# A change to a kernel

A Trainium2 kernel in raw Bass. Each change is traced through the code before it is run; then its result is given, and at the end why.

## The inputs

The reference program's inputs, by name, type and shape:

~~~text
x: float32 [16, 128, 128]
cond_1024: float32 [16, 128]
fside_BxSx3_0: float32 [16, 128, 3]
L0_cond_norm1_w: float32 [128]
L0_cond_qkv_w: float32 [384, 128]
L0_cond_q_norm_w: float32 [8]
L0_cond_k_norm_w: float32 [8]
L0_cond_proj_w: float32 [128, 128]
L0_cond_proj_b: float32 [128]
L0_cond_norm2_w: float32 [128]
L0_cond_w1: float32 [341, 128]
L0_cond_w3: float32 [341, 128]
L0_cond_w2: float32 [128, 341]
L0_cond_ada_w: float32 [768, 128]
L0_cond_ada_b: float32 [768]
L1_cond_norm_g: float32 [128]
L1_cond_norm_b: float32 [128]
L1_cond_Wq: float32 [128, 128]
L1_cond_bq: float32 [128]
L1_cond_Wk: float32 [128, 128]
L1_cond_bk: float32 [128]
L1_cond_Wv: float32 [128, 128]
L1_cond_bv: float32 [128]
L1_cond_emb_W: float32 [128, 256]
L1_cond_emb_b: float32 [256]
L1_cond_sn_g: float32 [128]
L1_cond_sn_b: float32 [128]
L1_cond_out_W: float32 [128, 128]
L1_cond_out_b: float32 [128]
~~~

## The kernel

This version passes the check below. Parts that the changes do not touch are left out, as marked.

~~~python
import math
import numpy as np
import concourse.bass as bass
from concourse import mybir
from concourse.alu_op_type import AluOpType as ALU
from contextlib import ExitStack
F32 = mybir.dt.float32
BF16 = mybir.dt.bfloat16
I32 = mybir.dt.int32
ACT = mybir.ActivationFunctionType
X_AXIS = mybir.AxisListType.X
B, T, D = 16, 128, 128
H = 16
DH = D // H
ROPE = DH // 6 * 6
AXES = ROPE // 2
FFN = int(2 * (4 * D) / 3)
FC = -(-FFN // 128)
LAST = FFN - (FC - 1) * 128
UNIT = 2
U = B // UNIT
PARTS3 = 3
ROWS3 = 32 * PARTS3
PADDED = 16
ROUNDS = 2
NC = 4
VSTEP = 32
VSIDE = 272
VCOLS = 544
NKB, NVP, NXS, NQK = 4, 8, 4, 4
EPS0, EPS1 = 1e-6, 1e-5
SCALE = DH ** -0.5
MAGIC = 0x5F3759DF
ROUND = 1.5 * 2.0 ** 23
TWO_PI_A = 6.28125
TWO_PI_B = float(np.float32(round((2 * math.pi - TWO_PI_A) * 2 ** 21) / 2 ** 21))
TWO_PI_C = 2 * math.pi - TWO_PI_A - TWO_PI_B
PI_BELOW = 3.1415925
A1, S1, G1, GB1, A2, S2, G2, A3, S3, NMOD = range(10)
R_ADA, R_N1, R_PB, R_N2, R_NG, R_NB, R_BK, R_EB, R_SG, R_SB, NROW = 0, 6, 7, 8, 9, 10, 11, 12, 14, 15, 16
FIRST_ROWS = 7
HEAD_B, MID_B, EARLY = 4, 8, 2
FIFTH6, FIVE4, THREE2 = -5.0 / 3.0, 1.25, 1.5
FRONT_B = 6
TBL = 4 * DH
LAST_A, LAST_POOL = B + 2, B - 4
CD_STEPS = U + 9
def is_seq(b):
    return not isinstance(b, int) or 0 <= b < B
def wait(eng, sem, value):
    if not isinstance(value, int) or value > 0:
        eng.wait_ge(sem, value)
def at(t, k):
    return isinstance(t, int) and t == k
def is_unit(u):
    return not isinstance(u, int) or 0 <= u < U
def dit_then_linear_attention(nc, x, cond, pos, norm1_w, qkv_w, q_norm_w, k_norm_w, proj_w, proj_b,
                              norm2_w, w1, w3, w2, ada_w, ada_b, norm_g, norm_b, Wq, bq, Wk, bk, Wv,
                              bv, emb_W, emb_b, sn_g, sn_b, out_W, out_b, out):
    ctx = ExitStack()
    with ctx:
        def sb(name, shape, dt=F32):
            return ctx.enter_context(nc.sbuf_tensor(name, shape, dt))
        def sem(name):
            return ctx.enter_context(nc.semaphore(name))
        ident = sb("ident", [128, 128])
        ones = sb("ones", [1, 128])
        blocks = sb("blocks", [128, 128])
        windows = sb("windows", [128, 2, 8])
        pmask = sb("pmask", [128, 2])
        rowmask = sb("rowmask", [128, 1])
        xin = sb("xin", [128, B, D])
        cond_n = sb("cond_n", [B, D])
        params_a = sb("params_a", [FIRST_ROWS, D])
        params_b = sb("params_b", [NROW - FIRST_ROWS, D])
        bqv = sb("bqv", [1, 3 * D])
        posn = sb("posn", [128, B * AXES])
        qkw = sb("qkw", [128, 2, DH])
        qkw_row = sb("qkw_row", [1, 2 * DH])
        qkv_n = sb("qkv_n", [128, 3, D])
        proj_n = sb("proj_n", [128, D])
        w1_n = sb("w1_n", [128, FC, D])
        w3_n = sb("w3_n", [128, FC, D])
        w2_n = sb("w2_n", [128, FC * 128])
        ada_n = sb("ada_n", [128, 6, D])
        emb_n = sb("emb_n", [128, 2 * D])
        lin_n = sb("lin_n", [128, 3, D])
        outw_n = sb("outw_n", [128, D])
        adaT = sb("adaT", [128, 6 * D])
        qkvT = sb("qkvT", [128, 3 * D])
        projT = sb("projT", [128, D])
        w1T = sb("w1T", [128, FC * 128])
        w3T = sb("w3T", [128, FC * 128])
        w2T = sb("w2T", [128, FC, D])
        lin = sb("lin", [128, 3, D])
        outw = sb("outw", [128, D])
        nbb = sb("nbb", [128, 128])
        bias_qvo = sb("bias_qvo", [128, 3 * D])
        bias_high = sb("bias_high", [128, 3 * D], BF16)
        bias_mid = sb("bias_mid", [128, 3 * D], BF16)
        bias_rest = sb("bias_rest", [128, 3 * D])
        bias_parts = sb("bias_parts", [ROWS3, 3 * D], BF16)
        share = sb("share", [ROWS3, 128], BF16)
        centre = sb("centre", [128, 128])
        linc = sb("linc", [128, 3, D])
        minus_half = sb("minus_half", [128, MID_B])
        gate = sb("gate", [128, B, D])
        bias_k = sb("bias_k", [128, 1])
        par = sb("par", [128, NROW])
        condT = sb("condT", [128, B])
        csilu = sb("csilu", [128, B])
        ctanh = sb("ctanh", [128, B])
        modr = sb("modr", [128, 6, B])
        embr = sb("embr", [128, 2, B])
        mods = sb("mods", [128, B, NMOD])
        ang = sb("ang", [128, 3, B * AXES])
        sincos = sb("sincos", [128, 3, B, AXES])
        turns = sb("turns", [128, B * AXES])
        rope = sb("rope", [128, B, TBL])
        res = sb("res", [128, B, D])
        big = res
        ms = sb("ms", [128, B])
        rstd_x = sb("rstd_x", [128, B])
        def many(name, count, *shape):
            return [sb(f"{name}{p}", [128, *shape]) for p in range(count)]
        xs = many("xs", NXS, D)
        hT = many("hT", 2, T)
        qk = many("qk", NQK, 2 * H, DH)
        sq = many("sq", 2, 2 * H, DH)
        nms = many("nms", 2, 2, 2 * H)
        ns = many("ns", 2, 2, 2 * H)
        ny = many("ny", 2, 2, 2 * H)
        nt = sb("nt", [128, 2, 2 * H])
        nw = sb("nw", [128, 2, 2 * H])
        nt_early = sb("nt_early", [128, 2, 2 * H])
        nw_early = sb("nw_early", [128, 2, 2 * H])
        three_halves = sb("three_halves", [128, 2, 2 * H])
        partner = many("partner", 2, 2 * H, ROPE)
        rot = many("rot", 2, 2 * H, DH)
        qkpad = many("qkpad", NKB, 2, H, PADDED)
        kBD = many("kBD", NKB, 2, 2, T)
        qTs = many("qTs", 2, 2, T)
        qTm = many("qTm", 2, 2, T)
        probs = many("probs", NC, 2, 2, T)
        vpad = many("vpad", NVP, VCOLS)
        oT4 = sb("oT4", [128, 2 * T])
        rsum = sb("rsum", [128, H])
        o = sb("o", [128, H, DH])
        oT = sb("oT", [128, T])
        pr = sb("pr", [128, T])
        x1 = sb("x1", [128, B, D])
        def two(name, *shape):
            return [sb(f"{name}{p}", [128, *shape]) for p in range(2)]
        rstd1 = sb("rstd1", [128, B])
        squares1 = sb("squares1", [128, B, 2])
        spread1 = sb("spread1", [128, B])
        ms1 = sb("ms1", [128, B])
        xs2 = two("xs2", UNIT, D)
        hT2 = two("hT2", UNIT, T)
        th = [sb(f"th{c}", [128, UNIT * T]) for c in range(FC)]
        yg = [sb(f"yg{c}", [128, UNIT * T]) for c in range(FC)]
        ff = [sb(f"ff{c}", [128, UNIT * T]) for c in range(FC)]
        fg = sb("fg", [128, UNIT, T])
        x2 = sb("x2", [128, B, D])
        bn = sb("bn", [128, B, 6])
        bn2 = sb("bn2", [128, B, 6])
        mv2 = sb("mv2", [128, B, 2])
        var2 = sb("var2", [128, B])
        rstd2 = sb("rstd2", [128, B])
        xs3 = two("xs3", UNIT, D)
        hT3 = two("hT3", UNIT, T)
        kmax = sb("kmax", [128, UNIT])
        knb = two("knb", UNIT)
# ... lines 174 to 181 left out
        qrec = two("qrec", UNIT, H)
        nmr3 = sb("nmr3", [128, B])
        qxT = two("qxT", UNIT, T)
        cx = two("cx", UNIT, D)
        y = sb("y", [128, B, D])
        bn3 = sb("bn3", [128, B, 6])
        mv3 = sb("mv3", [128, B, 2])
        var3 = sb("var3", [128, B])
        rstd3 = sb("rstd3", [128, B])
        xs4 = two("xs4", UNIT, D)
        hT4 = two("hT4", UNIT, T)
        th4 = two("th4", UNIT * T)
        hs = two("hs", UNIT * T)
        gated = two("gated", UNIT, D)
        bank = [ctx.enter_context(nc.psum_tensor(f"bank{i}", [128, 512], F32)) for i in range(8)]
        S_BANK, E_BANK, T_BANK, P_BANK, O_BANK, W_BANK = (0, 1), (2, 3), 4, 5, 6, 7
        GU_BANK, F_BANK, FT_BANK, X_BANK = (0, 1, 4), 2, 3, 7
        XC_BANK, QV_BANK, K_BANK, KT_BANK, CTX_BANK, QT_BANK, Y_BANK, XD_BANK, OUT_BANK = 7, 5, 6, 0, 1, 4, 2, 3, 0
# ... lines 200 to 284 left out
        c_xs = sem("c_xs")
        c_xsT = sem("c_xsT")
        c_hT = sem("c_hT")
        c_qv = sem("c_qv")
        c_k = sem("c_k")
# ... lines 290 to 302 left out
        c_ctx = sem("c_ctx")
        c_krec = sem("c_krec")
        c_cx = sem("c_cx")
        c_yp = sem("c_yp")
        c_y = sem("c_y")
        c_bn = sem("c_bn")
        c_mv = sem("c_mv")
        d_var = sem("d_var")
        d_rstd = sem("d_rstd")
        d_nmr = sem("d_nmr")
        d_xs = sem("d_xs")
        d_xsT = sem("d_xsT")
        d_hT = sem("d_hT")
        d_th = sem("d_th")
        d_hs = sem("d_hs")
        d_op = sem("d_op")
        d_gated = sem("d_gated")
        ld_gate = sem("ld_gate")
        NEWT, SEED, EARLY_NEWT = 10, 3, 7
        N_FIRST, N_SMALL, N_W, N_REST = 16 * 3, 16 * 8, 16 * 5, 16 * 8
        N_CONSTS = 10
        N_ROPE, N_ROPE_V = 8, 4
        P_COND, P_ADA1, P_MOD, P_QKV, P_ADA, P_MODS, P_PAR, P_W1, P_W3, P_W2, P_BIAS, P_LIN = range(1, 13)
        A_SQUARE, A_QKV, A_MID, A_SIN, A_ADA, A_W1, A_W3, A_TANH, A_DONE, A_SQUARES, A_OUTW = 1, 2, 3, 4, 5, 6, 7, 8, 10, 18, 19
        V_COND, V_ADA1, V_MS, V_MOD, V_QKW, V_ANG, V_MSMID, V_MODR, V_MODS, V_LIN, V_BIAS, V_DONE = (
            2, 3, 5, 8, 9, 18, 20, 22, 27, 31, 37, 38)
        block = ctx.enter_context(nc.Block())
        def heads(tile):
            return tile.rearrange("p (s h) d -> p s h d", s=2)
        def table(b, kind):
            return rope[:, b, 2 * DH * kind:2 * DH * (kind + 1)].rearrange("p (s d) -> p s d", s=2)
        def rope_part(eng, q, s, sm):
            own, other = s * DH, 2 * DH + s * DH
            for k in range(2):
                w_own = qkw[:, s:s + 1, k:ROPE:2].to_broadcast([128, B, AXES])
                w_other = qkw[:, s:s + 1, 1 - k:ROPE:2].to_broadcast([128, B, AXES])
                q.tensor_tensor(rope[:, :, own + k:own + ROPE:2], sincos[:, 1, :, :], w_own, ALU.mult).then_inc(sm, 1)
                signed = sincos[:, 0, :, :] if k else sincos[:, 2, :, :]
                q.tensor_tensor(rope[:, :, other + k:other + ROPE:2], signed, w_other, ALU.mult).then_inc(sm, 1)
        def score_bank(b, r, i):
            return bank[(E_BANK if b < EARLY and r == 1 else S_BANK)[i]]
        def scored(b, r, i):
            if b < EARLY:
                return ((s_s0, s_s1), (h_s0, h_s1))[r][i], b + 1
            return (s_s0, s_s1)[i], ROUNDS * b + r - 1
        def front_bank(b):
            return bank[O_BANK if b < FRONT_B and b % 2 else W_BANK]
        def pair(u):
            return slice(u * UNIT, (u + 1) * UNIT)
        def dyn_pair(u):
            return bass.ds(u * UNIT, UNIT)
        def flat(t_):
            return t_[:, :, :].rearrange("p u t -> p (u t)")
        def column(u, j, col):
            return mods[:, bass.ds(u * UNIT + j, 1), col:col + 1].rearrange("p a f -> p (a f)")
        def c_range():
            return range(CD_STEPS)
        def blocks_gpsimd(g):
            q = nc.gpsimd
            def wide(t_, u):
                return t_[:, pair(u)].unsqueeze(2).to_broadcast([128, UNIT, D])
            def split_biases():
                g.wait_ge(pv_v, V_BIAS)
                q.tensor_copy(bias_high[:, :], bias_qvo[:, :]).then_inc(c_bias, 1)
                g.wait_ge(c_bias, 1)
                q.tensor_tensor(bias_rest[:, :], bias_qvo[:, :], bias_high[:, :], ALU.subtract).then_inc(c_bias, 1)
                g.wait_ge(c_bias, 2)
                q.tensor_copy(bias_mid[:, :], bias_rest[:, :]).then_inc(c_bias, 1)
                q.tensor_copy(bias_parts[0:32, :], bias_high[0:32, :]).then_inc(c_bias, 1)
                g.wait_ge(c_bias, 4)
                q.tensor_copy(bias_parts[32:64, :], bias_mid[32:64, :]).then_inc(c_bias, 1)
                g.wait_ge(c_bias, 5)
                q.tensor_tensor(bias_parts[64:96, :], bias_rest[64:96, :], bias_mid[64:96, :], ALU.subtract).then_inc(c_bias, 1)
                g.wait_ge(c_bias, 6)
            def rms1(u):
                n, cols = 6 * u, pair(u)
                g.wait_ge(s_bn, UNIT * u + UNIT)
                q.tensor_tensor(squares1[:, cols, :], bn[:, cols, 1:6:3], bn[:, cols, 1:6:3], ALU.mult).then_inc(b_ms, 1)
                q.tensor_tensor(spread1[:, cols], bn[:, cols, 2], bn[:, cols, 5], ALU.add).then_inc(b_ms, 1)
                g.wait_ge(b_ms, n + 1)
                q.tensor_tensor(ms1[:, cols], squares1[:, cols, 0], squares1[:, cols, 1], ALU.add).then_inc(b_ms, 1)
                g.wait_ge(b_ms, n + 2)
                q.tensor_scalar(spread1[:, cols], spread1[:, cols], 1.0 / D, EPS0, ALU.mult, ALU.add).then_inc(b_ms, 1)
                g.wait_ge(b_ms, n + 3)
                q.tensor_scalar(ms1[:, cols], ms1[:, cols], 0.5, 0.0, ALU.mult, ALU.add).then_inc(b_ms, 1)
                g.wait_ge(b_ms, n + 5)
                q.tensor_tensor(ms1[:, cols], ms1[:, cols], spread1[:, cols], ALU.add).then_inc(b_ms, 1)
                g.wait_ge(b_ms, n + 6)
                q.tensor_tensor(rstd1[:, cols], ms1[:, cols], minus_half[:, 0:UNIT], ALU.pow).then_inc(b_rstd, 1)
            def std(u, ready, mv, var, added, rstd, made):
                g.wait_ge(ready, u + 1)
                q.tensor_scalar(var[:, pair(u)], mv[:, pair(u), 1], 1.0, EPS1, ALU.mult, ALU.add).then_inc(added, 1)
                g.wait_ge(added, u + 1)
                q.tensor_tensor(rstd[:, pair(u)], var[:, pair(u)], minus_half[:, 0:UNIT], ALU.pow).then_inc(made, 1)
            def std2(u):
                if is_unit(u):
                    std(u, b_mv, mv2, var2, c_var, rstd2, c_rstd)
            for u in range(U):
                if u == 2:
                    split_biases()
                rms1(u)
                g.wait_ge(b_rstd, u + 1)
                wait(g, b_xsT, u - 1)
                q.tensor_tensor(xs2[u % 2][:, :, :], x1[:, pair(u), :], wide(rstd1, u), ALU.mult).then_inc(b_xs, 1)
                std2(u - 4)
            std2(U - 4)
            std2(U - 3)
            for t in c_range():
                if t == 1:
                    std2(U - 2)
                if t == 2:
                    std2(U - 1)
                u = t - 3
                if is_unit(u):
                    g.wait_ge(c_qmax, u + 1)
                    wait(g, c_qe, u - 1)
                    q.tensor_tensor(qs[u % 2][:, :, :, :], qvb[u % 2][:, :, 0:D].rearrange("p u (h d) -> p u h d", d=DH),
                                    qmax[u % 2][:, :, :].unsqueeze(3).to_broadcast([128, UNIT, H, DH]), ALU.subtract).then_inc(c_qs, 1)
                u = t - 8
                if is_unit(u):
                    g.wait_ge(d_gated, u + 1)
                    q.tensor_tensor(res[:, pair(u), :], gated[u % 2][:, :, :], x2[:, pair(u), :], ALU.add).then_inc(s_res, 1)
                u = t - 5
                if is_unit(u):
                    g.wait_ge(c_mv, u + 1)
                    q.tensor_scalar(nmr3[:, pair(u)], mv3[:, pair(u), 0], -1.0, 0.0, ALU.mult, ALU.add)
                    std(u, c_mv, mv3, var3, d_var, rstd3, d_rstd)
                    g.wait_ge(d_rstd, u + 1)
                    q.tensor_tensor(nmr3[:, pair(u)], nmr3[:, pair(u)], rstd3[:, pair(u)], ALU.mult).then_inc(d_nmr, 1)
                u = t
                if is_unit(u):
                    g.wait_ge(c_rstd, u + 1)
                    wait(g, c_xsT, u - 1)
                    q.tensor_tensor(xs3[u % 2][:, :, :], x2[:, pair(u), :], wide(rstd2, u), ALU.mult).then_inc(c_xs, 1)
        def blocks_scalar(a, start=None):
            q = nc.scalar
            def modulated(dst, u, p, src, shift, scale):
                for j in range(UNIT):
                    last = q.activation(dst[p][:, j, :], src[:, j * T:(j + 1) * T], ACT.Identity,
                                        bias=column(u, j, shift), scale=column(u, j, scale))
                return last
            def tanh(t, c):
                u = t + 1
                if is_unit(u):
                    a.wait_ge(b_gu, FC * u + c + 1)
                    wait(a, b_y, FC * (u - 1) + c + 1)
                    q.activation(th[c][:, :], bank[GU_BANK[c]][:, 0:UNIT * T], ACT.Tanh, scale=0.5).then_inc(b_th, 1)
            def b_first(t):
                tanh(t, 0)
            def b_input(t, p):
                if is_unit(t + 2):
                    a.wait_ge(b_xsT, t + 3)
                    wait(a, b_gu, FC * (t + 1))
                    modulated(hT2, t + 2, p, bank[X_BANK], S2, A2).then_inc(b_hT, 1)
            def b_rest(t):
                tanh(t, 1)
                tanh(t, 2)
            def b_step(t, p):
                b_first(t)
                b_input(t, p)
                b_rest(t)
            if start is None:
                return b_first, b_input, b_rest
            for t in range(start, U):
                b_step(t, t % 2)
            a.wait_ge(pv_v, V_BIAS)
            for t in c_range():
                u = t - 2
                if is_unit(u):
                    a.wait_ge(c_nb, u + 1)
                    wait(a, c_kxTp, u - 1)
                    for j in range(UNIT):
                        last = q.activation(kx[u % 2][:, j, :], bank[K_BANK][:, j * T:(j + 1) * T], ACT.Exp,
                                            bias=knb[u % 2][:, j:j + 1])
                    last.then_inc(c_kx, 1)
                u = t - 1
                if is_unit(u):
                    a.wait_ge(c_qv, u + 1)
                    wait(a, c_qmax, u - 1)
                    wait(a, c_qs, u - 1)
                    wait(a, c_ctx, u - 1)
                    q.activation(qvb[u % 2][:, :, 0:2 * D], bank[QV_BANK][:, :].rearrange("p (u f) -> p u f", f=2 * D),
                                 ACT.Copy).then_inc(c_qvb, 1)
                u = t - 3
                if is_unit(u):
                    a.wait_ge(c_qxTp, u + 1)
                    wait(a, c_yp, u - 1)
                    q.activation(flat(qxT[u % 2]), bank[QT_BANK][:, 0:UNIT * T], ACT.Copy).then_inc(c_qxT, 1)
                u = t - 2
                if is_unit(u):
                    a.wait_ge(c_qs, u + 1)
                    wait(a, c_qsum, u - 1)
                    wait(a, c_qxTp, u - 1)
                    q.activation(qe[u % 2][:, :, :, :].rearrange("p u h d -> p (u h d)"),
                                 qs[u % 2][:, :, :, :].rearrange("p u h d -> p (u h d)"), ACT.Exp).then_inc(c_qe, 1)
                u = t - 5
                if is_unit(u):
                    a.wait_ge(d_xsT, u + 1)
                    wait(a, d_hs, u - 1)
                    modulated(hT4, u, u % 2, bank[XD_BANK], S3, A3).then_inc(d_hT, 1)
                    a.wait_ge(d_hT, u + 1)
                    q.activation(th4[u % 2][:, :], flat(hT4[u % 2]), ACT.Tanh, scale=0.5).then_inc(d_th, 1)
                u = t - 2
                if is_unit(u):
                    a.wait_ge(c_kxTp, u + 1)
                    wait(a, c_ctx, u - 1)
                    q.activation(flat(kxT[u % 2]), bank[KT_BANK][:, 0:UNIT * D], ACT.Copy).then_inc(c_kxT, 1)
                u = t - 4
                if is_unit(u):
                    a.wait_ge(d_nmr, u + 1)
                    wait(a, d_xsT, u - 1)
                    for j in range(UNIT):
                        last = q.activation(xs4[u % 2][:, j, :], y[:, UNIT * u + j, :], ACT.Identity,
                                            bias=nmr3[:, UNIT * u + j:UNIT * u + j + 1], scale=rstd3[:, UNIT * u + j:UNIT * u + j + 1])
                    last.then_inc(d_xs, 1)
        def blocks_vector(v, start=None):
            q = nc.vector
            def gate_(t, c):
                u = t + 1
                if is_unit(u):
                    v.wait_ge(b_th, FC * u + c + 1)
                    q.scalar_tensor_tensor(yg[c][:, :], th[c][:, :], 1.0, bank[GU_BANK[c]][:, 0:UNIT * T], ALU.add,
                                           ALU.mult).then_inc(b_y, 1)
            def gated_(t, c):
                u = t + 1
                if is_unit(u):
                    v.wait_ge(b_y, FC * u + c + 1)
                    wait(v, b_fm, u)
                    q.tensor_tensor(ff[c][:, :], bank[GU_BANK[c]][:, UNIT * T:], yg[c][:, :], ALU.mult).then_inc(b_ff, 1)
            def b_fed(t):
                if is_unit(t):
                    v.wait_ge(b_fm, t + 1)
                    wait(v, b_fgT, t)
                    q.tensor_tensor(fg[:, :, :], bank[F_BANK][:, 0:UNIT * T].rearrange("p (u t) -> p u t", t=T),
                                    mods[:, dyn_pair(t), G2:G2 + 1].to_broadcast([128, UNIT, T]), ALU.mult).then_inc(b_fg, 1)
            def b_first(t):
                gate_(t, 0)
            def b_rest(t):
                gated_(t, 0)
                gate_(t, 1)
                gated_(t, 1)
                gate_(t, 2)
                if is_unit(t):
                    v.wait_ge(b_fgT, t + 1)
                    q.tensor_tensor(x2[:, dyn_pair(t), :], bank[FT_BANK][:, 0:UNIT * D].rearrange("p (u f) -> p u f", f=D),
                                    x1[:, dyn_pair(t), :], ALU.add).then_inc(b_x2, 1)
                    v.wait_ge(b_x2, t + 1)
                gated_(t, 2)
                if is_unit(t):
                    for j in range(UNIT):
                        last = q.bn_stats(bn2[:, UNIT * t + j, :], x2[:, UNIT * t + j, :])
                    last.then_inc(b_bn, 1)
                    v.wait_ge(b_bn, t + 1)
                    for j in range(UNIT):
                        last = q.bn_aggr(mv2[:, UNIT * t + j, :], bn2[:, UNIT * t + j, :])
                    last.then_inc(b_mv, 1)
            def b_step(t):
                b_fed(t)
                b_first(t)
                b_rest(t)
            if start is None:
                return b_fed, b_first, b_rest
            def c_step(t):
                u = t - 3
                if is_unit(u):
                    v.wait_ge(c_qsum, u + 1)
                    wait(v, c_y, u - 1)
                    q.reciprocal(qrec[u % 2][:, :, :].rearrange("p u h -> p (u h)"),
                                 qsum[:, :, :].rearrange("p u h -> p (u h)")).then_inc(c_qrec, 1)
                u = t - 2
                if is_unit(u):
                    v.wait_ge(c_qvb, u + 1)
                    wait(v, c_qs, u - 1)
                    q.tensor_reduce(qmax[u % 2][:, :, :], qvb[u % 2][:, :, 0:D].rearrange("p u (h d) -> p u h d", d=DH),
                                    X_AXIS, ALU.max).then_inc(c_qmax, 1)
                u = t - 6
                if is_unit(u):
                    v.wait_ge(d_th, u + 1)
                    wait(v, d_op, u - 1)
                    q.scalar_tensor_tensor(hs[u % 2][:, :], th4[u % 2][:, :], 1.0, flat(hT4[u % 2]), ALU.add,
                                           ALU.mult).then_inc(d_hs, 1)
                u = t - 4
                if is_unit(u):
                    v.wait_ge(c_y, u + 1)
                    for j in range(UNIT):
                        last = q.bn_stats(bn3[:, UNIT * u + j, :], y[:, UNIT * u + j, :])
                    last.then_inc(c_bn, 1)
                u = t - 3
                ctx_ = bank[CTX_BANK][:, 0:UNIT * (D + 1)].rearrange("p (u f) -> p u f", f=D + 1)
                if is_unit(u):
                    v.wait_ge(c_ctx, u + 1)
                    q.reciprocal(krec[:, :], ctx_[:, :, D:D + 1].rearrange("p u a -> p (u a)")).then_inc(c_krec, 1)
                u = t - 4
                if is_unit(u):
                    v.wait_ge(c_bn, u + 1)
                    for j in range(UNIT):
                        last = q.bn_aggr(mv3[:, UNIT * u + j, :], bn3[:, UNIT * u + j, :])
                    last.then_inc(c_mv, 1)
                u = t - 3
                if is_unit(u):
                    v.wait_ge(c_krec, u + 1)
                    wait(v, c_yp, u - 1)
                    for j in range(UNIT):
                        last = q.scalar_tensor_tensor(cx[u % 2][:, j, :], ctx_[:, j, 0:D], krec[:, j:j + 1],
                                                      blocks[:, :], ALU.mult, ALU.mult)
                    last.then_inc(c_cx, 1)
                u = t - 6
                if is_unit(u):
                    v.wait_ge(d_op, u + 1)
                    wait(v, s_res, u - 1)
                    if u == 0:
                        v.wait_ge(ld_gate, 16)
                    q.tensor_tensor(gated[u % 2][:, :, :], bank[OUT_BANK][:, 0:UNIT * D].rearrange("p (u f) -> p u f", f=D),
                                    gate[:, pair(u), :], ALU.mult).then_inc(d_gated, 1)
                u = t
                if is_unit(u):
                    v.wait_ge(c_xsT, u + 1)
                    wait(v, c_k, u - 1)
                    q.tensor_copy(flat(hT3[u % 2]), bank[XC_BANK][:, 0:UNIT * T]).then_inc(c_hT, 1)
                u = t - 1
                if is_unit(u):
                    v.wait_ge(c_k, u + 1)
                    q.tensor_reduce(kmax[:, :], bank[K_BANK][:, 0:UNIT * T].rearrange("p (u t) -> p u t", t=T),
                                    X_AXIS, ALU.max, negate=True).then_inc(c_km, 1)
                u = t - 2
                if is_unit(u):
                    v.wait_ge(c_qe, u + 1)
                    q.tensor_reduce(qsum[:, :, :], qe[u % 2][:, :, :, :], X_AXIS, ALU.add).then_inc(c_qsum, 1)
                u = t - 1
                if is_unit(u):
                    v.wait_ge(c_km, u + 1)
                    wait(v, c_kx, u - 1)
                    q.tensor_scalar(knb[u % 2][:, :], kmax[:, :], bias_k[:, 0:1], bias_k[:, 0:1], ALU.subtract,
                                    ALU.add).then_inc(c_nb, 1)
                u = t - 3
                if is_unit(u):
                    v.wait_ge(c_yp, u + 1)
                    v.wait_ge(c_qrec, u + 1)
                    q.tensor_tensor(y[:, pair(u), :].rearrange("p u (h d) -> p (u h) d", d=DH),
                                    bank[Y_BANK][:, 0:UNIT * D].rearrange("p (g d) -> p g d", d=DH),
                                    qrec[u % 2][:, :, :].rearrange("p u h -> p (u h)").unsqueeze(2).to_broadcast([128, UNIT * H, DH]),
                                    ALU.mult).then_inc(c_y, 1)
            for t in range(start, U):
                if t >= U - 1:
                    c_step(t - (U - 1))
                b_step(t)
            for t in c_range():
                if t >= 1:
                    c_step(t)
        def blocks_tensor(e, start=None):
            q = nc.tensor
            def turned(dst, src, sm):
                for j in range(UNIT):
                    last = q.transpose(dst[:, j * 128:(j + 1) * 128], src(j), ident[:, :])
                last.then_inc(sm, 1)
            def hidden(t, p, c):
                u = t + 1
                if is_unit(u):
                    if c == 0:
                        e.wait_ge(b_hT, u + 1)
                        if at(u, 0):
                            e.wait_ge(s_max, NC * B)
                            e.wait_ge(s_kq, B)
                            e.wait_ge(pv_v, V_DONE)
                    wait(e, b_ff, FC * (u - 1) + c + 1)
                    q.matmul(bank[GU_BANK[c]][:, 0:UNIT * T], w1T[:, c * 128:c * 128 + 128], flat(hT2[1 - p]), start=True, stop=True)
                    q.matmul(bank[GU_BANK[c]][:, UNIT * T:], w3T[:, c * 128:c * 128 + 128], flat(hT2[1 - p]), start=True,
                             stop=True).then_inc(b_gu, 1)
            def back(t, c):
                if is_unit(t):
                    e.wait_ge(b_ff, FC * t + c + 1)
                    if c == 0:
                        wait(e, b_fg, t)
                        if at(t, 0):
                            e.wait_ge(s_p, NC * B)
                    last = q.matmul(bank[F_BANK][:, 0:UNIT * T], w2T[:, c, :], ff[c][:, :], start=c == 0, stop=c == FC - 1)
                    if c == FC - 1:
                        last.then_inc(b_fm, 1)
            def b_first(t, p):
                back(t, 0)
                hidden(t, p, 0)
            def b_input(t, p):
                if is_unit(t + 2):
                    e.wait_ge(b_xs, t + 3)
                    wait(e, b_hT, t + 2)
                    if at(t, -2):
                        e.wait_ge(s_v, B)
                        e.wait_ge(pv_v, V_BIAS)
                    turned(bank[X_BANK], lambda j: xs2[p][:, j, :], b_xsT)
            def b_rest(t, p):
                back(t, 1)
                back(t, 2)
                hidden(t, p, 1)
                hidden(t, p, 2)
                if is_unit(t):
                    e.wait_ge(b_fg, t + 1)
                    wait(e, b_x2, t)
                    turned(bank[FT_BANK], lambda j: fg[:, j, :], b_fgT)
            def b_step(t, p):
                b_first(t, p)
                b_input(t, p)
                b_rest(t, p)
            if start is None:
                return b_first, b_input, b_rest
            def c_step(t):
                u = t - 3
                if is_unit(u):
                    e.wait_ge(c_kxT, u + 1)
                    if u == 0:
                        e.wait_ge(b_ff, FC * U)
                    wait(e, c_cx, u)
                    for j in range(UNIT):
                        last = q.matmul(bank[CTX_BANK][:, j * (D + 1):(j + 1) * (D + 1)], kxT[u % 2][:, j, :],
                                        qvb[u % 2][:, j, D:2 * D + 1], start=True, stop=True)
                    last.then_inc(c_ctx, 1)
                u = t - 5
                if is_unit(u):
                    e.wait_ge(d_xs, u + 1)
                    if u == 0:
                        e.wait_ge(b_x2, U)
                    wait(e, d_hT, u)
                    turned(bank[XD_BANK], lambda j: xs4[u % 2][:, j, :], d_xsT)
                u = t - 3
                if is_unit(u):
                    e.wait_ge(c_qe, u + 1)
                    wait(e, c_qxT, u)
                    turned(bank[QT_BANK], lambda j: qe[u % 2][:, j, :, :].rearrange("p h d -> p (h d)"), c_qxTp)
                u = t - 6
                if is_unit(u):
                    e.wait_ge(d_hs, u + 1)
                    if u == 0:
                        e.wait_ge(pv_a, A_OUTW)
                    e.wait_ge(c_kxT, min(u + 4, U))
                    for j in range(UNIT):
                        dst = bank[OUT_BANK][:, j * D:(j + 1) * D]
                        q.matmul(dst, hs[u % 2][:, j * T:(j + 1) * T], outw[:, :], start=True, stop=False)
                        last = q.matmul(dst, share[:, :], bias_parts[:, 2 * D:], start=False, stop=True)
                    last.then_inc(d_op, 1)
                u = t
                if is_unit(u):
                    e.wait_ge(c_xs, u + 1)
                    if u == 0:
                        e.wait_ge(b_hT, U)
                    wait(e, c_hT, u)
                    turned(bank[XC_BANK], lambda j: xs3[u % 2][:, j, :], c_xsT)
                u = t - 1
                if is_unit(u):
                    e.wait_ge(c_hT, u + 1)
                    if u == 0:
                        e.wait_ge(s_on, B)
                        e.wait_ge(pv_v, V_DONE)
                    wait(e, c_kx, u)
                    q.matmul(bank[K_BANK][:, 0:UNIT * T], linc[:, 2, :], flat(hT3[u % 2]), start=True, stop=True).then_inc(c_k, 1)
                u = t - 3
                if is_unit(u):
# ... lines 758 to 774 left out
                if is_unit(u):
                    e.wait_ge(c_hT, u + 1)
                    wait(e, c_qvb, u)
                    if u == 0:
                        e.wait_ge(s_x1, B)
                        e.wait_ge(c_bias, 6)
                    for j in range(UNIT):
                        dst = bank[QV_BANK][:, j * 2 * D:(j + 1) * 2 * D]
                        q.matmul(dst, hT3[u % 2][:, j, :], linc[:, 0:2, :].rearrange("p c f -> p (c f)"), start=True, stop=False)
                        last = q.matmul(dst, share[:, :], bias_parts[:, 0:2 * D], start=False, stop=True)
                    last.then_inc(c_qv, 1)
# ... lines 786 to 793 left out
        def _(sp):
# ... lines 795 to 822 left out
            for u in range(U):
                sp.wait_ge(s_res, u + 1)
                sp.dma_start(out[pair(u), :, :].rearrange("b t f -> t b f"), res[:, pair(u), :]).then_inc(stored, 16)
            sp.wait_ge(stored, 16 * U)
        @block.gpsimd
        def _(g):
# ... lines 829 to 858 left out
            def values_seeded(first):
                for k in range(first, first + NVP // 2):
                    q.memset(vpad[k][:, :], 0.0).then_inc(seeded_g, 1)
                    g.wait_ge(seeded_g, 2 * k + 1)
                    sides = vpad[k][:, :].rearrange("p (a c) -> p a c", a=2)[:, :, 0:8 * VSTEP].rearrange("p a (i c) -> p a i c", c=VSTEP)
                    q.memset(sides[:, :, :, DH:DH + 1], 1.0).then_inc(seeded_g, 1)
            values_seeded(0)
            def input_rstd(rows, ready):
                g.wait_ge(pv_v, ready)
                q.tensor_tensor(rstd_x[:, rows], ms[:, rows], minus_half[:, 0:rows.stop - rows.start], ALU.pow).then_inc(p_rstd, 1)
# ... lines 869 to 907 left out
            def rsqrt_of_heads(b):
# ... lines 909 to 917 left out
                g.wait_ge(s_newton, done + 2)
                q.tensor_tensor(t_, three_halves[:, :, :], t_, ALU.subtract).then_inc(s_newton, 1)
                g.wait_ge(s_newton, done + 3)
                q.tensor_tensor(y_, y_, t_, ALU.mult).then_inc(s_newton, 1)
# ... lines 922 to 933 left out
            def added(b):
                if not is_seq(b):
                    return
                g.wait_ge(s_r1, b + 1)
                q.tensor_tensor(rot[b % 2][:, :, 0:ROPE], rot[b % 2][:, :, 0:ROPE], partner[b % 2][:, :, :],
                                ALU.add).then_inc(s_ad, 1)
# ... lines 940 to 983 left out
        def _(a):
            q = nc.scalar
            def input_rows(rows, sm):
                a.dma_start(xin[:, rows, :], x[rows, :, :].rearrange("b t f -> t b f")).then_inc(sm, 16)
# ... lines 988 to 994 left out
            a.wait_ge(pt, P_QKV)
            q.activation(qkvT[:, :], bank[3][:, 0:3 * D], ACT.Copy).then_inc(pv_a, 1)
            def first_modulations():
                a.wait_ge(pt, P_ADA)
                q.activation(adaT[:, 2 * D:6 * D], bank[2][:, :], ACT.Copy).then_inc(pv_a, 1)
            def angles():
                a.wait_ge(pv_v, V_ANG)
                q.activation(sincos[:, :, :, :].rearrange("p s b c -> p (s b c)"),
                             ang[:, :, :].rearrange("p s n -> p (s n)"), ACT.Sin).then_inc(pv_a, 1)
            def input_squares(rows, sm):
                a.wait_ge(sm, 16)
                q.activation(big[:, rows, :], xin[:, rows, :], ACT.Square).then_inc(pv_a, 1)
            def silu_input():
                a.wait_ge(pv_v, V_COND)
                q.activation(ctanh[:, :], condT[:, :], ACT.Tanh, scale=0.5).then_inc(pv_a, 1)
            def weights(made, src, dst, scale):
                a.wait_ge(pt, made)
                q.activation(dst, src, ACT.Copy, scale=scale).then_inc(pv_a, 1)
            def mod(b, col):
                return mods[:, b, col:col + 1]
            def exp(t, r, i):
                if not is_seq(t):
                    return
                a.wait_ge((s_e0, s_e1)[i], ROUNDS * t + r + 1)
                wait(a, s_o, ROUNDS * (t - 1) + r + 1)
                q.activation(probs[2 * r + i][:, :, :, :].rearrange("p f a t -> p (f a t)"), bank[E_BANK[i]][:, :],
                             ACT.Exp, scale=SCALE).then_inc(s_p, 1)
            def projected(b):
                if not is_seq(b):
                    return
                a.wait_ge(s_proj, b + 1)
                wait(a, s_prT, b)
                q.activation(pr[:, :], bank[P_BANK][:, 384:512], ACT.Identity, bias=mod(b, GB1), scale=mod(b, G1)).then_inc(s_pr, 1)
            def modulated_input(b):
                if not is_seq(b):
                    return
                a.wait_ge(s_xsT, b + 1)
                wait(a, s_qkv, b - 1)
                q.activation(hT[b % 2][:, :], front_bank(b)[:, 0:T], ACT.Identity, bias=mod(b, S1), scale=mod(b, A1)).then_inc(s_hT, 1)
            def queries_and_max(b):
                if not is_seq(b):
                    return
                a.wait_ge(s_tp, b + 1)
                wait(a, s_e0, ROUNDS * (b - 1))
                wait(a, s_e1, ROUNDS * (b - 1))
                q.activation(qTm[b % 2][:, :, :].rearrange("p f t -> p (f t)"), bank[P_BANK][:, 0:2 * T], ACT.Copy).then_inc(s_qTm, 1)
            def squares(b):
                if not is_seq(b):
                    return
                a.wait_ge(s_qkv, b + 1)
                wait(a, s_ss, b - 1)
                q.activation(sq[b % 2][:, :, :].rearrange("p h d -> p (h d)"), front_bank(b)[:, 128:128 + 2 * D], ACT.Square).then_inc(s_sq, 1)
            def queries_keys(b):
                if not is_seq(b):
                    return
                wait(a, s_pa, b - NQK + 1)
                wait(a, s_r1, b - NQK + 1)
                q.activation(qk[b % NQK][:, :, :].rearrange("p h d -> p (h d)"), front_bank(b)[:, 128:128 + 2 * D], ACT.Copy).then_inc(s_qk, 1)
            def values(b):
                if not is_seq(b):
                    return
                wait(a, s_o, ROUNDS * (b - NVP + 1))
                if b < NVP:
                    a.wait_ge(seeded_g, 2 * b + 2)
                spread = vpad[b % NVP][:, :].rearrange("p (a c) -> p a c", a=2)[:, :, 0:8 * VSTEP].rearrange(
                    "p a (i c) -> p i a c", c=VSTEP)[:, :, :, 0:DH]
                q.activation(spread, front_bank(b)[:, 384:512].rearrange("p (i a d) -> p i a d", i=8, a=2), ACT.Copy).then_inc(s_v, 1)
            def attended(b):
                if not is_seq(b):
                    return
                a.wait_ge(s_oTp, b + 1)
                wait(a, s_proj, b)
                q.activation(oT[:, :], bank[P_BANK][:, 256:384], ACT.Copy).then_inc(s_oT, 1)
            def summed(b):
                if not is_seq(b):
                    return
                a.wait_ge(s_o, ROUNDS * (b + 1))
                wait(a, s_oq, b)
                q.activation(oT4[:, :], bank[O_BANK][:, 0:2 * T], ACT.Copy).then_inc(s_oT4, 1)
            def front(b):
                modulated_input(b)
                squares(b)
                queries_keys(b)
                values(b)
            def square_sums_of_rows():
                a.wait_ge(ld_x, 16)
                for b in range(MID_B, B):
                    q.activation(big[:, b, :], xin[:, b, :], ACT.Square, scale=D ** -0.5, accum_out=ms[:, b:b + 1]).then_inc(pv_a, 1)
            def input_normed(b):
                a.wait_ge(p_rstd, 2)
                a.wait_ge(s_xs, b)
                a.wait_ge(s_xsT, b - NXS + 1)
                q.activation(xs[b % NXS][:, :], xin[:, b, :], ACT.Identity, scale=rstd_x[:, b:b + 1]).then_inc(s_xs, 1)
# ... lines 1088 to 1136 left out
            for t in range(LAST_A):
# ... lines 1138 to 1159 left out
                if t == B - 6:
                    a.wait_ge(ld_rest, N_REST)
                    q.activation(outw[:, :], outw_n[:, :], ACT.Copy, scale=0.5).then_inc(pv_a, 1)
            blocks_scalar(a, 2)
        @block.vector
# ... lines 1165 to 1167 left out
            def count(ins):
                nonlocal n
                n += 1
                ins.then_inc(pv_v, 1)
            def did(ins):
                count(ins)
                v.wait_ge(pv_v, n)
            def keys_seeded():
                for tile in qkpad:
                    q.memset(tile[:, :, :, :], 0.0).then_inc(seeded, 1)
                for k, tile in enumerate(qkpad):
                    v.wait_ge(seeded, k + 1)
                    q.memset(tile[:, 1, :, DH:DH + 1], 1.0).then_inc(seeded, 1)
# ... lines 1181 to 1188 left out
            def mean_squares(rows, ready, done):
                v.wait_ge(pv_a, ready)
                did(q.tensor_reduce(ms[:, rows], big[:, rows, :], X_AXIS, ALU.add))
                did(q.tensor_scalar(ms[:, rows], ms[:, rows], 1.0 / D, EPS0, ALU.mult, ALU.add))
                assert n == done
            def input_normed(b):
                wait(v, s_xsT, b - NXS + 1)
                q.tensor_scalar(xs[b % NXS][:, :], xin[:, b, :], rstd_x[:, b:b + 1], None, ALU.mult).then_inc(s_xs, 1)
# ... lines 1197 to 1222 left out
            def other_modulations():
                v.wait_ge(pt, P_PAR)
                count(q.tensor_copy(par[:, FIRST_ROWS:], bank[1][:, 64:64 + NROW - FIRST_ROWS]))
                did(q.tensor_tensor(modr[:, 2:6, :], bank[1][:, 0:4 * B].rearrange("p (c b) -> p c b", b=B),
                                    par[:, R_ADA + 2:R_ADA + 6].unsqueeze(2).to_broadcast([128, 4, B]), ALU.add))
                assert n == V_MODR
            def gates():
                count(q.tensor_copy(mods[:, :, G1], modr[:, 2, :]))
                count(q.tensor_scalar(mods[:, :, GB1], modr[:, 2, :], par[:, R_PB:R_PB + 1], None, ALU.mult))
                count(q.tensor_scalar(mods[:, :, A2], modr[:, 4, :], 1.0, par[:, R_N2:R_N2 + 1], ALU.add, ALU.mult))
                count(q.tensor_copy(mods[:, :, S2], modr[:, 3, :]))
                count(q.tensor_copy(mods[:, :, G2], modr[:, 5, :]))
                assert n == V_MODS
# ... lines 1236 to 1253 left out
            def centred():
                v.wait_ge(pt, P_LIN)
                count(q.tensor_copy(linc[:, :, :].rearrange("p c f -> p (c f)"), bank[T_BANK][:, 0:3 * D]))
                assert n == V_DONE
            def masks():
                v.wait_ge(consts, N_CONSTS)
                q.tensor_reduce(pmask[:, :], windows[:, 0, :].rearrange("p (j a) -> p a j", a=2), X_AXIS, ALU.add).then_inc(masked, 1)
                q.tensor_reduce(rowmask[:, :], windows[:, 1:2, :], X_AXIS, ALU.add).then_inc(masked, 1)
                v.wait_ge(masked, 2)
# ... lines 1263 to 1270 left out
            def sums(b):
                return bank[O_BANK][:, 2 * T:4 * T].rearrange("p (h w) -> p h w", w=PADDED)
            def reciprocals(b):
                if not is_seq(b):
                    return
                v.wait_ge(s_oq, b + 1)
                q.reciprocal(rsum[:, :], sums(b)[:, :, DH]).then_inc(s_rec, 1)
            def attended(b):
                if not is_seq(b):
                    return
                v.wait_ge(s_rec, b + 1)
                wait(v, s_oTp, b)
                q.tensor_tensor(o[:, :, :], sums(b)[:, :, 0:DH], rsum[:, :].unsqueeze(2).to_broadcast([128, H, DH]),
                                ALU.mult).then_inc(s_on, 1)
# ... lines 1285 to 1293 left out
            def queries(b):
                if not is_seq(b):
                    return
                q.tensor_scalar(qTs[b % 2][:, :, :].rearrange("p f t -> p (f t)"), bank[T_BANK][:, 0:2 * T], rowmask[:, 0:1], None,
                                ALU.mult).then_inc(s_kq, 1)
            def after_attention(b):
                if not is_seq(b):
                    return
                v.wait_ge(s_prT, b + 1)
                q.tensor_tensor(x1[:, b, :], bank[P_BANK][:, 256:384], xin[:, b, :], ALU.add).then_inc(s_x1, 1)
            def spread_of(b):
                if not is_seq(b):
                    return
                v.wait_ge(s_x1, b + 1)
                q.bn_stats(bn[:, b, :], x1[:, b, :]).then_inc(s_bn, 1)
            def square_sums(b):
                if not is_seq(b):
                    return
                v.wait_ge(s_sq, b + 1)
                q.tensor_reduce(nms[b // 2 % 2][:, b % 2, :], sq[b % 2][:, :, :], X_AXIS, ALU.add).then_inc(s_ss, 1)
# ... lines 1314 to 1343 left out
            def early_normed(b):
                v.wait_ge(s_ad, b + 1)
                q.tensor_tensor(qkpad[b % NKB][:, :, :, :].rearrange("p s h d -> p (s h) d")[:, :, 0:DH], rot[b % 2][:, :, :],
                                ny[0][:, b, :].unsqueeze(2).to_broadcast([128, 2 * H, DH]), ALU.mult).then_inc(h_nm, 1)
# ... lines 1348 to 1407 left out
        def _(e):
# ... lines 1409 to 1428 left out
            def first_modulations():
                e.wait_ge(ld_ada, 16)
                for c in range(2, 6):
                    last = q.transpose(bank[2][:, (c - 2) * 128:(c - 1) * 128], ada_n[:, c, :], ident[:, :])
                last.then_inc(pt, 1)
# ... lines 1434 to 1442 left out
            def prepare_hidden(src):
                e.wait_ge(ld_w, N_W)
                for c in range(FC):
                    last = q.transpose(bank[P_BANK][:, c * 128:c * 128 + 128], src[:, c, :], ident[:, :])
                last.then_inc(pt, 1)
            def prepare_outputs():
                for c in range(FC):
                    q.transpose(bank[P_BANK][:, c * 128:c * 128 + 128], w2_n[:, c * 128:c * 128 + 128], ident[:, :])
                e.wait_ge(ld_proj, 32)
                q.transpose(bank[P_BANK][:, FC * 128:FC * 128 + 128], proj_n[:, :], ident[:, :]).then_inc(pt, 1)
# ... lines 1453 to 1468 left out
            def prepare_centred():
                e.wait_ge(s_kq, B)
                q.matmul(bank[T_BANK][:, 0:3 * D], centre[:, :], lin[:, :, :].rearrange("p c f -> p (c f)"), start=True,
                         stop=True).then_inc(pt, 1)
# ... lines 1473 to 1482 left out
            def round_(t, r):
# ... lines 1484 to 1492 left out
                for f in range(2):
# ... lines 1494 to 1501 left out
                    if is_seq(t):
                        for k in range(2):
                            for i in range(2):
                                row = 32 * (2 * r + i)
                                rows = slice(row, row + 32)
                                last = q.matmul(bank[E_BANK[i]][:, (2 * f + k) * T:(2 * f + k + 1) * T], kBD[t % NKB][rows, f, k, :],
                                                qTm[t % 2][rows, f, :], start=True, stop=True)
                                if f == 1 and k == 1:
                                    last.then_inc((s_e0, s_e1)[i], 1)
            def projection(b):
                if not is_seq(b):
                    return
                e.wait_ge(s_oT, b + 1)
                q.matmul(bank[P_BANK][:, 384:512], projT[:, :], oT[:, :], start=True, stop=True).then_inc(s_proj, 1)
            def token_major(b):
                if not is_seq(b):
                    return
                e.wait_ge(s_oT4, b + 1)
                for r in range(2):
                    last = q.transpose(bank[O_BANK][:, (2 + r) * T:(3 + r) * T], oT4[:, r * T:(r + 1) * T], ident[:, :])
                last.then_inc(s_oq, 1)
            def halves(dst, at_, b, s):
                for f in range(2):
                    last = q.transpose(dst[:, at_ + f * T:at_ + (f + 1) * T],
                                       qkpad[b % NKB][:, s, 8 * f:8 * f + 8, :].rearrange("p h d -> p (h d)"), ident[:, :])
                return last
# ... lines 1528 to 1537 left out
            def input_turned(b):
                if not is_seq(b):
                    return
                e.wait_ge(s_xs, b + 1)
                wait(e, s_v, b - 1 if b < FRONT_B else b)
                q.transpose(front_bank(b)[:, 0:T], xs[b % NXS][:, :], ident[:, :]).then_inc(s_xsT, 1)
            def projected_turned(b):
                if not is_seq(b):
                    return
                e.wait_ge(s_pr, b + 1)
                q.transpose(bank[P_BANK][:, 256:384], pr[:, :], ident[:, :]).then_inc(s_prT, 1)
            def queries_keys_values(b):
                if not is_seq(b):
                    return
                e.wait_ge(s_hT, b + 1)
                q.matmul(front_bank(b)[:, 128:512], hT[b % 2][:, :], qkvT[:, :], start=True, stop=True).then_inc(s_qkv, 1)
            def queries_and_max(b):
                if not is_seq(b):
                    return
                e.wait_ge(s_max, NC * (b + 1))
                wait(e, s_x1, b - 2)
                halves(bank[P_BANK], 0, b, 0).then_inc(s_tp, 1)
# ... lines 1560 to 1651 left out
_INS = ['x', 'cond_1024', 'fside_BxSx3_0', 'L0_cond_norm1_w', 'L0_cond_qkv_w', 'L0_cond_q_norm_w', 'L0_cond_k_norm_w',
# ... lines 1653 to 1656 left out
def kernel(**inputs):
# ... lines 1658 to 1663 left out
    for name in _INS:
        a = _np.ascontiguousarray(inputs[name])
        arrays[f"in_{name}_dram"] = a
        args.append(nc.dram_tensor(f"in_{name}_dram", a.shape, _mybir.dt.from_np(a.dtype), kind="ExternalInput").ap())
    args.append(nc.dram_tensor("out_0_dram", (B, T, D), _mybir.dt.float32, kind="ExternalOutput").ap())
# ... lines 1669 to 1672 left out
~~~

## The check

Each version is built for the chip and then run in the instruction-level simulator with its race detector on. The run must end, and the outputs must be finite and agree with the reference within bounds. A version can fail by a data race, a semaphore race, a deadlock, NaN or inf, wrong values, a read of memory that it has not written, or a refusal by the build. The simulator fills memory that was never written with NaN and refuses most reads of bytes that still belong to an earlier tile.

## Change 1, to the kernel above

~~~diff
--- before.py
+++ after.py
@@ -45,6 +45,7 @@
 TBL = 4 * DH
 LAST_A, LAST_POOL = B + 2, B - 4
 CD_STEPS = U + 9
+JOIN, DRAIN = 2, U - 2
 def is_seq(b):
     return not isinstance(b, int) or 0 <= b < B
 def wait(eng, sem, value):
@@ -425,10 +426,12 @@
                 u = t - 5
                 if is_unit(u):
                     g.wait_ge(c_mv, u + 1)
-                    q.tensor_scalar(nmr3[:, pair(u)], mv3[:, pair(u), 0], -1.0, 0.0, ALU.mult, ALU.add)
+                    if u < DRAIN:
+                        q.tensor_scalar(nmr3[:, pair(u)], mv3[:, pair(u), 0], -1.0, 0.0, ALU.mult, ALU.add)
                     std(u, c_mv, mv3, var3, d_var, rstd3, d_rstd)
-                    g.wait_ge(d_rstd, u + 1)
-                    q.tensor_tensor(nmr3[:, pair(u)], nmr3[:, pair(u)], rstd3[:, pair(u)], ALU.mult).then_inc(d_nmr, 1)
+                    if u < DRAIN:
+                        g.wait_ge(d_rstd, u + 1)
+                        q.tensor_tensor(nmr3[:, pair(u)], nmr3[:, pair(u)], rstd3[:, pair(u)], ALU.mult).then_inc(d_nmr, 1)
                 u = t
                 if is_unit(u):
                     g.wait_ge(c_rstd, u + 1)
@@ -467,6 +470,10 @@
                 b_step(t, t % 2)
             a.wait_ge(pv_v, V_BIAS)
             for t in c_range():
+                u = t
+                if u == 0:
+                    a.wait_ge(c_xsT, u + 1)
+                    q.activation(flat(hT3[u % 2]), bank[XC_BANK][:, 0:UNIT * T], ACT.Copy).then_inc(c_hT, 1)
                 u = t - 2
                 if is_unit(u):
                     a.wait_ge(c_nb, u + 1)
@@ -483,6 +490,10 @@
                     wait(a, c_ctx, u - 1)
                     q.activation(qvb[u % 2][:, :, 0:2 * D], bank[QV_BANK][:, :].rearrange("p (u f) -> p u f", f=2 * D),
                                  ACT.Copy).then_inc(c_qvb, 1)
+                u = t
+                if 0 < u < JOIN:
+                    a.wait_ge(c_xsT, u + 1)
+                    q.activation(flat(hT3[u % 2]), bank[XC_BANK][:, 0:UNIT * T], ACT.Copy).then_inc(c_hT, 1)
                 u = t - 3
                 if is_unit(u):
                     a.wait_ge(c_qxTp, u + 1)
@@ -508,7 +519,7 @@
                     wait(a, c_ctx, u - 1)
                     q.activation(flat(kxT[u % 2]), bank[KT_BANK][:, 0:UNIT * D], ACT.Copy).then_inc(c_kxT, 1)
                 u = t - 4
-                if is_unit(u):
+                if is_unit(u) and u < DRAIN:
                     a.wait_ge(d_nmr, u + 1)
                     wait(a, d_xsT, u - 1)
                     for j in range(UNIT):
@@ -606,6 +617,16 @@
                         last = q.scalar_tensor_tensor(cx[u % 2][:, j, :], ctx_[:, j, 0:D], krec[:, j:j + 1],
                                                       blocks[:, :], ALU.mult, ALU.mult)
                     last.then_inc(c_cx, 1)
+                u = t - 4
+                if is_unit(u) and u >= DRAIN:
+                    v.wait_ge(d_rstd, u + 1)
+                    wait(v, d_xsT, u - 1)
+                    v.wait_ge(d_xs, u)
+                    for j in range(UNIT):
+                        b = UNIT * u + j
+                        last = q.tensor_scalar(xs4[u % 2][:, j, :], y[:, b, :], mv3[:, b, 0:1], rstd3[:, b:b + 1], ALU.subtract,
+                                               ALU.mult)
+                    last.then_inc(d_xs, 1)
                 u = t - 6
                 if is_unit(u):
                     v.wait_ge(d_op, u + 1)
@@ -615,7 +636,7 @@
                     q.tensor_tensor(gated[u % 2][:, :, :], bank[OUT_BANK][:, 0:UNIT * D].rearrange("p (u f) -> p u f", f=D),
                                     gate[:, pair(u), :], ALU.mult).then_inc(d_gated, 1)
                 u = t
-                if is_unit(u):
+                if is_unit(u) and u >= JOIN:
                     v.wait_ge(c_xsT, u + 1)
                     wait(v, c_k, u - 1)
                     q.tensor_copy(flat(hT3[u % 2]), bank[XC_BANK][:, 0:UNIT * T]).then_inc(c_hT, 1)
~~~

### Trace

1. Hunks in order.
- Constants: `JOIN, DRAIN = 2, U - 2`, so 2 and 6 with U = 8.
- Pool, `u = t - 5`: both `nmr3` instructions and the wait on `d_rstd` apply only to u = 0..5. `std(...)` stays for all u.
- Scalar: at t = 0 a copy of XC_BANK (bank 7) into `hT3[0]`, incrementing `c_hT`.
- Scalar: at t = 1, after the `qvb` copy, the same into `hT3[1]`.
- Scalar: `xs4` is made only for u = 0..5.
- Vector: a new `tensor_scalar` into `xs4[u % 2]` for u = 6, 7 at t = 10, 11, incrementing `d_xs`.
- Vector: the `hT3` copy is kept only for u >= 2.

2. Is `c_hT` still met by one increment per value? Values 1 and 2 come from Scalar, 3..8 from Vector. Vector's u = 2 copy waits `c_xsT` 3. Tensor issues that transpose pair only after `wait(e, c_hT, u)` with u = 2, so both Scalar increments have landed. Scalar's u = 1 copy waits `c_xsT` 2, whose transposes waited for `c_hT` 1. The values come in one order, closed by `wait(e, c_hT, u)`.

3. The `hT3` slots. Scalar writes slots 0 and 1 for the first time, so the dropped `wait(v, c_k, u - 1)` had values -1 and 0 there and `wait` would emit nothing. Vector overwrites slot 0 at u = 2 with `c_k` >= 1, so K's matmul of u = 0 has read it. The QV matmul of u = 0 also reads slot 0. It stands in Tensor's step 0, before the u = 2 transposes of step 2, and the Trainium skill says in its TensorE page that matmuls start and complete in program order. `c_xsT` 3 therefore covers it. Slot 1 goes the same way at u = 3 with `c_xsT` 4.

4. Bank 7. Its previous reader is Scalar's `modulated` from X_BANK, and Tensor waits `b_hT` U before the first XC transpose. Scalar then reads after `c_xsT` 1, and Tensor rewrites the bank only after `c_hT` 1. After u = 1, Tensor rewrites after `c_hT` 2. No two engines are in the bank together. Scalar may read PSUM and write fp32 to SBUF, and source [128, 256] matches `flat(hT3[...])`.

5. Can Scalar's wait at t = 0 close a cycle? By then Scalar has gone through `b_step(6)`, whose `tanh` calls serve u = 7, and `b_input(5)` made `b_hT` reach 8. `b_step(7)` contains nothing for Scalar. The XC transposes of Tensor's c_step(0) need `c_xs` 1 and `b_hT` 8. Pool gives `c_xs` 1 from `c_rstd` 1, already made by `std2`. Nothing in those transposes needs Scalar's t = 0 copy or anything later on Scalar. Tensor's main loop order is left out, but the old Vector c_step(0) already waited for `c_xsT` 1 before Vector's `b_step(7)`, and Vector now waits for less there.

6. Scalar at t = 1: first `qvb` u = 0 waits `c_qv` 1, then `hT3[1]` waits `c_xsT` 2. Tensor's step 0 ends with QV u = 0 (needs `c_hT` 1, `c_bias` 6, `s_x1`), and its step 1 does XC u = 1 (needs `c_hT` 1), K u = 0 (needs `c_hT` 1), then QV u = 1 (needs `c_hT` 2). None ahead of QV u = 1 needs `c_hT` 2. That value is first needed by QV u = 1, behind QV u = 0 in the queue. Scalar at t = 2 does `kx` u = 0 after `c_nb` 1, which Vector makes at t = 1 without any wait on `c_hT`. Vector at t = 2 waits `c_qvb` 1, then `c_xsT` 3, met after Scalar's t = 1. The front runs through.

7. Does Vector lose protection with the removed `c_xsT` waits at u = 0, 1? Its next XC-phase access is `kmax` from bank 6 after `c_k` 1, and `c_k` 1 implies `c_hT` 1 and `c_xsT` 1. Its `b_step(7)` accesses have their own waits `b_fm`, `b_fgT`, `b_x2`, `b_bn`. No uncovered access remains.

8. Values of the new `xs4`. Before: `y*rstd3 + (-mean*rstd3)`. Now `(y - mv3[:, b, 0:1]) * rstd3[:, b:b+1]`, with b = 12, 13 at u = 6 and 14, 15 at u = 7. This is the same number up to rounding. The two pointer scalars are both fp32 [128, 1], which satisfies the Vector page's equal-dtype rule. All operands are SBUF at partition 0.

9. Producers at u = 6. `y` was written at t = 9 and `c_y` 7 was waited at t = 10 by `bn_stats` on this queue. `mv3` comes from this engine's `bn_aggr`, and the Trainium skill's Vector page warns that a same-engine read needs a semaphore. The block has no wait on `c_mv`. Is the mean possibly stale? `v.wait_ge(d_rstd, 7)` needs Pool's `pow`, which follows `g.wait_ge(ready, u + 1)` on `c_mv` 7, the increment on the last `bn_aggr`. That chain orders mean and rstd both. At u = 7 the values are `d_rstd` 8 and `c_mv` 8.

10. Slots of `xs4`. u = 6 writes slot 0, last read by Tensor's u = 4 transposes: `wait(v, d_xsT, 5)` covers them. Slot 0's earlier Scalar write is covered by `v.wait_ge(d_xs, 6)`. u = 7 writes slot 1, last read at u = 5: `d_xsT` 6. The increments of `d_xs`: Scalar gives 1..6, then Vector waits for 6 before giving 7, and for 7 before giving 8. The wait sits before the write, so no value of `d_xs` can be met by two different increments.

11. Does the new Vector wait at t = 10 cycle with Pool? `d_rstd` 7 is made in Pool's step 11. Ahead of it there, `res` u = 3 waits `d_gated` 4, made by Vector at t = 9. Pool's step 10 needs `c_qmax` 8 (Vector t = 9), `d_gated` 3 (t = 8) and `c_mv` 6 (t = 9). `c_mv` 7 stands before the new block in Vector's t = 10. At t = 11, `d_rstd` 8 sits in Pool's step 12, behind `d_gated` 5, which Vector makes at t = 10 after the new block, and `c_mv` 8 stands earlier in t = 11. Neither closes a loop.

12. With Scalar: `d_xs` 6 is the last item of Scalar's t = 9. Its needs include `c_nb` 8 (Vector t = 8), `c_qxTp` 7 (Tensor step 9), `c_qs` 8 (Pool step 10), `d_xsT` 5 (Tensor step 9), `d_hs` 3, `c_kxTp` 8, `d_nmr` 6 (Pool step 10, u = 5 still below DRAIN). The `c_kxTp` producer is left out, but Vector's t = 10 already waited for `c_ctx` 8, whose matmul needs `c_kxT` 8, behind that same wait. Nothing printed needs Vector's t = 10. `d_xsT` 6 at t = 11 is Tensor's step 10, on `d_xs` 6 and `d_hT` 5, both Scalar t = 9.

13. Downstream: Tensor's step 11 waits `d_xs` 7, supplied at Vector t = 10. Scalar at t = 11 waits `d_xsT` 7. Vector hs u = 6 at t = 12 waits `d_th` 7. The loops reach t = 16, so u = 7 finishes.

14. Pool without its wait on `d_rstd` for u = 6, 7: do two `d_rstd` increments become unordered? Pool's u = 7 `std` waits `c_mv` 8, made by Vector at t = 11 after it waited for `d_rstd` 7. `nmr3` columns 12..15 are unwritten, and the printed readers, Pool's `tensor_tensor` with `rstd3` and Scalar's `xs4`, stop at u = 5. `d_nmr` ends at 6 and its highest printed wait is 6.

15. Weighing: no fault found. The riskiest new access is Vector's read of `mv3` in the drain block, ordered only through Pool, and closed by `v.wait_ge(d_rstd, u + 1)` behind `g.wait_ge(ready, u + 1)`. Second is the handover of `d_xs`, closed by `v.wait_ge(d_xs, u)`. The forecast is a pass, with remaining doubt from the unseen Tensor lines.

Verdict before the run: it passes the check (chance of passing: 92 in 100).

### Result

The version passed the check. It also gave the right result on a Trainium2 chip.

## Why change 1 passed

A near version failed with a semaphore race:

~~~text
SemaphoreRace: DVE (I-2679) increments semaphore 213:d_xs from 5 to 6 and is not ordered after PE (I-4452)'s wait for it >= 5, which can be met by Activation (I-1663) (incremented it to 5) and also by this update: on hardware the wait may pass after either.
~~~

From that version to this one:

~~~diff
--- before.py
+++ after.py
@@ -46,5 +46,5 @@
 LAST_A, LAST_POOL = B + 2, B - 4
 CD_STEPS = U + 9
-JOIN, DRAIN = 2, U - 3
+JOIN, DRAIN = 2, U - 2
 def is_seq(b):
     return not isinstance(b, int) or 0 <= b < B
@@ -622,4 +622,5 @@
                     v.wait_ge(d_rstd, u + 1)
                     wait(v, d_xsT, u - 1)
+                    v.wait_ge(d_xs, u)
                     for j in range(UNIT):
                         b = UNIT * u + j
~~~

The weak place is the handover of `d_xs` from Scalar to Vector. Scalar raises it for u = 0..5 and Vector for u = 6, 7, while Tensor waits `e.wait_ge(d_xs, u + 1)` before each pair of transposes.

In the near version `DRAIN` was U - 3 = 5, so Vector's first increment was u = 5, from 5 to 6. Its only wait tied to Tensor's use of `xs4` was `wait(v, d_xsT, u - 1)`, value 4. That proves the u = 3 transposes done, not that Tensor's u = 4 wait for 5 has passed or that Scalar's fifth increment has landed. The message names exactly this: PE's wait for 5 can be met by Activation's increment or by DVE's.

Now `v.wait_ge(d_xs, u)` stands before the write. At u = 6 Vector waits for 6, which needs all six Scalar increments, and only then raises to 7. Lower thresholds are already met by Scalar's increments alone. Here an increment of `d_xs` that Tensor's wait does not count must be ordered after that wait or after the increments that the wait counts; it is ordered after the counted increments.

`DRAIN` moved as well and sets which unit is handed over. By the code, moving it alone leaves the same gap one unit later, with d_xsT 5 against Tensor's wait for 6 (not run).

The other handover, `c_hT`, holds because Tensor's u = 2 transposes wait `c_hT` 2 and Vector's u = 2 copy waits `c_xsT` 3.

The trace in hindsight. The forecast was right. Step 10 decided it: Vector waits for `d_xs` 6 before giving 7, which is the line that the near version lacked. Step 2 closes the same risk for `c_hT`, and step 9 the order of `mv3` through Pool. Steps 3 and 6 place the QV matmul of u = 0 in Tensor's step 0, but the line that sets its `u` is left out, so this rested on a guess. It matters: Scalar's t = 1 waits `c_qv` 1 before it gives `c_hT` 2, and Tensor's step 2 needs `c_hT` 2. Step 5 rested on Tensor's left-out main loop and step 12 on the left-out `c_kxTp` producer. The passing run settles these deadlock doubts.

To carry over. When the increments of one semaphore pass from one engine to another partway through a loop, check that the new engine, before adding its own, waits for the old engine's last increment or for something that the consumer does after its wait for that increment. A wait on the consumer's progress that lags by a slot gives neither order.
